# A change to a kernel

A Trainium2 kernel in Tile. Each change is traced through the code before it is run; then its result is given, and at the end why.

## The inputs

From the reference program:

~~~python
kernel_name = 'mk_decoder_postln_d1_seqx_r8_9e42a9'
~~~

The reference program's inputs, by name, type and shape:

~~~text
x: float32 [8, 128, 512]
ctx_4096: float32 [8, 128, 512]
L0_attn_scales_q: float32 [4, 4096]
L0_attn_scales_k: float32 [4, 1024]
L0_attn_scales_v: float32 [4, 1024]
L0_attn_scales_o: float32 [32, 512]
L0_attn_qw_q: int32 [512, 4096]
L0_attn_qw_k: int32 [512, 1024]
L0_attn_qw_v: int32 [512, 1024]
L0_attn_qw_o: int32 [4096, 512]
L0_xattn_Wq: float32 [512, 512]
L0_xattn_bq: float32 [512]
L0_xattn_Wk: float32 [512, 512]
L0_xattn_bk: float32 [512]
L0_xattn_Wv: float32 [512, 512]
L0_xattn_bv: float32 [512]
L0_ffn_weight: float32 [512, 512]
L0_ffn_lora_A: float32 [8, 512, 16]
L0_ffn_lora_B: float32 [8, 16, 512]
L0_ffn_gw1: float32 [32, 512]
L0_ffn_gb1: float32 [32]
L0_ffn_ln_gamma: float32 [32]
L0_ffn_ln_beta: float32 [32]
L0_ffn_gw2: float32 [8, 32]
L0_ffn_gb2: float32 [8]
~~~

## The kernel

This version passes the check below. Parts that the changes do not touch are left out, as marked.

~~~python
import math
from contextlib import ExitStack
import concourse.bass as bass
import concourse.tile as tile
from concourse import mybir
from concourse.bass import ts
from concourse.masks import make_causal_mask, make_identity
from concourse._compat import with_exitstack
F32 = mybir.dt.float32
F32R = mybir.dt.float32r
BF16 = mybir.dt.bfloat16
I32 = mybir.dt.int32
# ... lines 13 to 16 left out
P = 128
B, S, D = 8, 128, 512
N = B * S
KT = D // P
NH, NKV, HD = 32, 8, 128
REP = NH // NKV
COLS = (REP + 2) * HD
ZERO = 8.0
XH, XD = 16, 32
NE, R, TOPK = 8, 16, 2
GH = 4 * NE
FW = D + NE * R + GH
CAPACITY = int(3.0 * N / NE)
ALPHA = 1.0 / R
EPS = 1e-5
NEG = -1e30
HALF = 4
HN = HALF * S
LOAD = 10
# ... lines 36 to 41 stand in the diff
W_AT = (16, 17, 18, 23)
X_AT = (14, 15, 16, 17)
RAMP = 11
# ... lines 45 to 51 stand in the diff
SUM_ORDER = (0, 1, 2)
DIRECT = (6,)
FACTORS_AT = (1, 2)
WEIGH0_ON = 'vvgg'
WEIGH1_ON = 'vvgg'
LADD_AT = 4
GSUM_ON = 'g'
AV_SEQ = 'LAHXfNEJBWWhhGffKkfkMPWW'
GATES = ((0, 4, 'av'), (4, 2, 'sc'), (6, 1, 'po'), (7, 1, 'tr'))
# ... lines 61 to 63 left out
EVACUATE_ON = 'a'
LAST = (4, 5, 3, 0, 1, 2, 6, 7)
AGAIN = ((0, 'po'), (1, 'av'), (2, 'tr'))
END_SEQ = 'XefNPgfoTEfhGfOTfchusCfwppUUsFFfwpFDrFDfUrFDrFDFDFDDD'
SOFT_ON = 'v'
LOW_TURNS = ((0, 4, 'tr'), (4, 4, 'av'))
SPREADS = ((4, 2, 'v'), (0, 4, 'v'), (6, 2, 'g'))
WEIGHT_TURNS = ((0, 2, 'po'), (2, 4, 'av'), (6, 2, 'tr'))
# ... lines 72 to 78 stand in the diff
D_EXP = 3
D_NORM = 6
# ... lines 81 to 93 stand in the diff
S_EXP = 3
S_NORM = 7
# ... lines 96 to 105 stand in the diff
DELAYS = {
    "pl": (S_PL, D_PL),
    "cl": (S_CL, D_CL),
    "exp": (S_EXP, D_EXP),
    "norm": (S_NORM, D_NORM),
# ... lines 111 to 133 stand in the diff
def decoder_kernel(ctx: ExitStack, tc: tile.TileContext, a: dict, out: bass.AP):
    nc = tc.nc
    const = ctx.enter_context(tc.tile_pool(name="const", bufs=1))
    stat = ctx.enter_context(tc.tile_pool(name="stat", bufs=4))
    banks = ctx.enter_context(tc.tile_pool(name="banks", bufs=1, space=PSUM))
    def bank(tag, name, shape=(P, 512)):
        return banks.tile(
            list(shape), F32, tag=tag, name=name, bufs=BANKS[tag]
        )
    def pool(name, side="left", bufs=1):
        cm = tc.tile_pool(name=name, bufs=bufs, side=side)
        return cm, cm.__enter__()
    def close(cm):
# ... lines 147 to 162 stand in the diff
    def split(hi, lo, src, lo_engine=None):
        nc.scalar.copy(hi, src)
        (lo_engine or nc.vector).tensor_tensor(lo, src, f32(hi), ALU.subtract)
    def split2(hi, lo, src, n=1):
        nc.scalar.copy(hi, src)
        later(n, lambda: nc.vector.tensor_tensor(lo, src, f32(hi), ALU.subtract))
    def statistics(x, name, wait=0, aggregations=None, eps=None):
        st = stat.tile([P, 6], F32, tag="bn", name=f"bn_{name}")
# ... lines 171 to 173 left out
        def epsilon(engine):
            engine.tensor_scalar(rstd[:], mv[:, 1:2], EPS, None, ALU.add)
# ... lines 176 to 185 left out
        else:
            aggregations.append(aggregate)
        if aggregations is None:
            later(wait, power)
        else:
            aggregations.append(power)
        return mv, rstd
    def normalised(x, name):
# ... lines 194 to 198 left out
        nc.vector.tensor_scalar(rstd[:], mv[:, 1:2], EPS, None, ALU.add)
        nc.gpsimd.tensor_tensor(rstd[:], rstd[:], minus_half[:], ALU.pow)
        nmr = stat.tile([P, 1], F32, tag="nmr", name=f"nmr_{name}")
        nc.gpsimd.tensor_scalar(nmr[:], mv[:, 0:1], rstd[:], -1.0, ALU.mult, ALU.mult)
        return lambda: nc.scalar.activation(x, x, AF.Identity, scale=rstd[:], bias=nmr[:])
    def layernorm(dst, t, tag, wait=0):
        mv, rstd = statistics(acc[:, t, :], f"{tag}{t}", wait)
        return lambda: nc.vector.tensor_scalar(dst, acc[:, t, :], mv[:, 0:1], rstd[:], ALU.subtract, ALU.mult)
    delayed, slot, starting, instance = [], [0], [True], {}
    def later(n, f, projects=False):
        if slot[0] == 0 or n == 0:
            return f()
        delayed.append((slot[0] + n, f, projects))
    def delay(name):
        return DELAYS[name][0 if starting[0] else 1]
    def engine(name):
        n = instance[name] = instance.get(name, -1) + 1
        first = FIRST_ON[name]
        return nc.vector if (first[n] if n < len(first) else THEN_ON[name]) == "v" else nc.gpsimd
    def tick():
        slot[0] += 1
        due = sorted((d for d in delayed if d[0] <= slot[0]), key=lambda d: d[0])
        delayed[:] = [d for d in delayed if d[0] > slot[0]]
        for d in due:
            d[1]()
    def flush(of=(False, True)):
# ... lines 225 to 228 left out
    att_cm, att = pool("att")
    proj_cm, proj = pool("proj", "right")
    xp_cm, xp = pool("xp", "right")
    xh = xp.tile([P, KT, N], F32R, name="xh")
    xl = xp.tile([P, KT, N], F32R, name="xl")
    def load_qkv(g, w, kt):
        raw = proj.tile([P, COLS], I32, tag="raw", name=f"raw{g}_{kt}", bufs=3)
        nc.sync.dma_start(raw[:], a["qkv"][g, kt])
# ... lines 237 to 252 stand in the diff
        def whole(kt):
            if kt == 0:
                parts.append(bank("proj", f"ps{n}"))
            for i, (y, x) in enumerate(((w[:, kt, ts(j, HD)], xh), (w0_low(j)[:, kt, :], xh), (w[:, kt, ts(j, HD)], xl))):
                nc.tensor.matmul(
                    parts[0][:], y, x[:, kt, ts(hf, HN)], start=(kt == 0 and i == 0), stop=(kt == KT - 1 and i == 2)
                )
            if kt == KT - 1:
                nc.scalar.copy(dst, parts[0][:])
# ... lines 262 to 265 left out
        def group(kt):
            ps = bank("proj", f"ps{n}_{kt}")
            for i, x in enumerate((xh, xl)):
                nc.tensor.matmul(
                    ps[:], w[:, kt, ts(j, HD)], x[:, kt, ts(hf, HN)], start=(i == 0), stop=(i == 1)
                )
            sc = scales[:, g, j, kt : kt + 1]
            if kt == 0:
                p = proj.tile([P, HN], F32, tag="part", name=f"part{n}", bufs=4)
                nc.scalar.activation(p[:], ps[:], AF.Copy, scale=sc)
                parts.append(p)
            else:
                to = dst if kt == KT - 1 else parts[0][:]
                nc.vector.scalar_tensor_tensor(to, ps[:], sc, parts[0][:], ALU.mult, ALU.add)
# ... lines 280 to 282 left out
    def table(x):
        return x.unsqueeze(1).to_broadcast([P, HALF, S])
    def seqs(x):
        return x.rearrange("p (b s) -> p b s", b=HALF)
    def roped(g, hf, w, j, dst, m):
        n = f"{g}_{hf}_{j}"
        h = HD // 2
        x = proj.tile([P, HN], F32, tag="x", name=f"x{n}", bufs=3)
        def rope():
            sw = proj.tile([P, HN], F32, tag="sw", name=f"sw{n}", bufs=3)
            nc.sync.dma_start(sw[0:h], x[h:P])
            nc.sync.dma_start(sw[h:P], x[0:h])
            t = proj.tile([P, HN], F32, tag="t", name=f"t{n}", bufs=2)
            later(delay("cos"), lambda: engine("cos").tensor_tensor(seqs(t[:]), seqs(x[:]), table(cos_t[m]), ALU.mult), True)
# ... lines 297 to 322 stand in the diff
        for r in range(REP):
            nc.tensor.matmul(sc[:, r, :], t["q"][:, r, ts(j, S)], t["k"][:, ts(j, S)], start=True, stop=True)
        nmx = stat.tile([P, REP], F32, tag="nmx", name=f"nmx{n}")
        p = att.tile([P, REP, S], F32, tag="p", name=f"p{n}", bufs=LEAD + 1)
        for r in range(REP):
            nc.vector.tensor_tensor_reduce(
                out=p[:, r, :], in0=sc[:, r, :], in1=causal[:], scale=-1.0, scalar=3e38,
                op0=ALU.add, op1=ALU.min, accum_out=nmx[:, r : r + 1],
            )
        den = stat.tile([P, REP], F32, tag="den", name=f"den{n}")
        rden = stat.tile([P, REP], F32, tag="rden", name=f"rden{n}")
        def exponentials():
            for r in range(REP):
                nc.scalar.activation(
                    p[:, r, :], p[:, r, :], AF.Exp, scale=-1.0, bias=nmx[:, r : r + 1],
                    accum_out=den[:, r : r + 1],
                )
        def normalise():
            nc.vector.reciprocal(rden[:], den[:])
            nc.gpsimd.tensor_tensor(p[:], p[:], rden[:].unsqueeze(2).to_broadcast([P, REP, S]), ALU.mult)
        later(delay("exp"), exponentials)
        later(delay("norm"), normalise)
        return p
    def attention_turn(g, b, p):
        n = f"{g}_{b}"
# ... lines 348 to 393 stand in the diff
    def load_x(hf, k):
# ... lines 395 to 401 stand in the diff
    PIECES = [(slice(2 * i, 2 * i + 2), REP - 1, 2) for i in range(2)]
# ... lines 403 to 409 stand in the diff
        c = slice(j * HD, (j + m) * HD)
        nc.sync.dma_start(wraw[:, kts, c], wview[0][:, kts, c])
    def piece(x, n):
        return x.rearrange("p (k c) -> p k c", c=PIECES[n][2] * HD)
    def spread(n, tag):
        ps = bank(tag, f"spread{n}")[:, : sizes[n]]
        nc.tensor.matmul(ps, one_row, spread_w0[:1, starts[n] : starts[n + 1]], start=True, stop=True)
        return piece(ps, n)
    def load_spread(n0, n1):
        c = slice(starts[n0], starts[n1])
        nc.sync.dma_start(spread_w0[:, c], a["scales_first"][0, c].partition_broadcast(P))
    def scale_w0(n, scs):
        kts, j, m = PIECES[n]
        c = slice(j * HD, (j + m) * HD)
        x = piece(proj.tile([P, HN], F32, tag="part", name=f"scaled{n}", bufs=4)[:, : sizes[n]], n)
        nc.vector.scalar_tensor_tensor(x, wraw[:, kts, c], ZERO, scs, ALU.subtract, ALU.mult)
        nc.scalar.copy(w[:, kts, c], x)
        e = nc.vector if W0_ON[n] == "v" else nc.gpsimd
        if j + m <= REP:
            e.tensor_tensor(w0_q[:, kts, c], x, f32(w[:, kts, c]), ALU.subtract)
        else:
            for i in range(m):
                ci = slice(i * HD, (i + 1) * HD)
                e.tensor_tensor(w0_low(j + i)[:, kts, :], x[:, :, ci], f32(w[:, kts, ts(j + i, HD)]), ALU.subtract)
# ... lines 434 to 441 left out
    causal32 = proj.tile([P, P], F32, tag="x", name="causal32", bufs=3)
    make_causal_mask(nc, causal32, NEG)
    nc.vector.tensor_copy(causal[:], causal32[:])
    gw2 = const.tile([GH + 1, NE], F32, name="gw2")
    xb = {m: const.tile([P, KT], F32, name=f"xb{m}") for m in "kq"}
    rows = {"gb1": const.tile([P, GH], F32, name="row_gb1")}
    columns = {m: const.tile([GH, 1], F32, name=f"column_{m}") for m in ("gamma", "beta")}
    def load_small():
        nc.sync.dma_start(gw2[:], a["gw2T"])
        for m in "kq":
            nc.sync.dma_start(xb[m][:], a[f"b{m}T"])
        for m in columns:
            nc.sync.dma_start(columns[m][:], a[m])
# ... lines 455 to 477 stand in the diff
        bv_raw = att.tile([P, HN], F32, tag="k", name="bv_raw", bufs=2)[:2, :]
        nc.sync.dma_start(bv_raw, a["bv"].partition_broadcast(2))
        bias = kv.tile([2, D], F32R, name="bv_rows")
        both = kv.tile([2, P], F32R, name="both_rows")
        xk["cm"], work = pool("xwork", "right")
        c = xk["c"] = {
            m: [work.tile([P, HALF, KT, S], F32R, tag=f"c{m}{hf}", name=f"ctx{m}{hf}") for hf in range(2)] for m in "hl"
        }
        w = xk["w"]
        def bias_rows():
            nc.scalar.activation(both[:], ident[:2, :], AF.Copy, bias=1.0, scale=0.0)
            nc.scalar.copy(bias[:], bv_raw)
            nc.vector.tensor_tensor(bv_raw, bv_raw, f32(bias[:]), ALU.subtract)
            nc.vector.tensor_scalar(bias[:], f32(bias[:]), ident[:2, 0:1], None, ALU.mult)
            nc.vector.scalar_tensor_tensor(bias[:], bv_raw, ident[:2, 1:2], f32(bias[:]), ALU.mult, ALU.add)
        def context(hf, n):
            for kt in range(KT):
                x = (
                    c["h"][hf][:, :, kt, :],
                    c["l"][hf][:, :, kt, :],
                    seqs(xk[f"ctx{hf}"][:, kt, :]),
                    nc.gpsimd if kt % 2 else nc.vector,
                )
                later(n + 3 * kt, lambda x=x: split(*x))
        def keys(hf, o):
            half_c = {m: x[hf].rearrange("p b k s -> p k b s") for m, x in c.items()}
            def dst():
                if len(xk["kT"]) == hf:
                    xk["kT"].append(kv.tile([P, KT, HN], F32, tag=f"kT{hf}", name=f"xkT{hf}"))
                return xk["kT"][hf][:, o, :]
            return x_projection(dst, "k", w["k"], half_c, hf, o)
        def vals(t):
            bk = []
            hf, j = divmod(t, HALF)
            def part(kt):
                if kt == 0:
                    bk.append(bank("proj", f"pxv{t}"))
                for i, (x, y) in enumerate((("h", "h"), ("h", "l"), ("l", "h"))):
                    nc.tensor.matmul(
                        bk[0][:], c[x][hf][:, j, kt, :], w["v"][y][:, kt, :], start=(kt == 0 and i == 0), stop=False
                    )
                if kt == KT - 1:
                    nc.tensor.matmul(bk[0][:], both[:], bias[:], start=False, stop=True)
                    nc.scalar.copy(values_of(t), bk[0][:])
# ... lines 522 to 528 stand in the diff
                late.extend(keys(hf, o))
        for t in range(B):
            values_late.extend(vals(t))
        xk["work"], xk["kv"], xk["v"] = work, kv, []
# ... lines 533 to 539 stand in the diff
        bk = []
        def part(kt):
            if kt == 0:
                bk.append(bank("proj", f"px{m}{hf}_{o}"))
            ps = seqs(bk[0]) if m == "k" else bk[0]
            for i, (p, y) in enumerate((("h", "h"), ("h", "l"), ("l", "h"))):
                nc.tensor.matmul(
                    ps[:],
                    w[p][:, kt, ts(o, P)],
                    x[y][:, kt],
                    start=(kt == 0 and i == 0),
                    stop=(kt == KT - 1 and i == 2),
                )
            if kt == KT - 1:
                nc.scalar.activation(dst(), bk[0][:], AF.Identity, bias=xb[m][:, o : o + 1])
        return [lambda kt=kt: part(kt) for kt in range(KT)]
    qkv_w, o_w, halves = {0: w}, {0: wo}, {}
    def half(h):
        g, hf = divmod(h, 2)
        if g not in o_w:
            o_w[g] = new_o(g)
        return projections(g, hf, qkv_w[g], o_w[g])
    ctx.enter_context(tc.manual_schedule(engines=ORDERED))
    slot[0] = 1
    halves[0], units = half(0)
    probs = {}
    load_spread(last, last + 1)
    load_w0(last)
    load_x(1, 0)
    load_x(1, 1)
    scs = [spread(n, ("sc", "tr")[n]) for n in range(2)]
    scs += [piece(spread_w0[:, starts[n] : starts[n + 1]], n) for n in range(2, len(PIECES))]
    for n in range(2):
        scale_w0(n, scs[n])
    for kt in range(KT):
        split_x(0, kt)
    for i in range(2 * KT):
        units.pop(0)()
        tick()
        if i in W0_AT:
# ... lines 580 to 585 stand in the diff
    for i, u in enumerate(units, KT):
        tick()
# ... lines 588 to 594 stand in the diff
            b = PROBS_AT.index(i)
            probs[b] = attention_probs(0, b, halves[0])
        u()
        tick()
    units = more
    assert len(units) <= RAMP + WINDOW[3]
    turned, outs = {}, []
    steps = NKV * B
    def at(s):
        g, b = divmod(s, B)
        return g, b, halves[s // HALF]
    for s in range(steps):
        g, b, t = at(s)
        if s == STARTING:
            starting[0] = False
        w = (s + LEAD) % HALF
        if w == 0:
            h = (s + LEAD) // HALF + 1
            if h < 2 * NKV:
# ... lines 614 to 634 stand in the diff
        b0 = HALF - LEAD
        if b0 <= b < b0 + KT and g + 2 < NKV:
            if b == b0:
                qkv_w[g + 2] = new_qkv(g + 2)
            load_qkv(g + 2, qkv_w[g + 2], b - b0)
# ... lines 640 to 646 stand in the diff
            tick()
            if what == "p":
                done += 1
                n = len(now) * done // slots - len(now) * (done - 1) // slots
                start = len(now) * (done - 1) // slots
                for u in now[start : start + n]:
                    u()
            elif what == "T":
                turned[s] = attention_turn(g, b, probs.pop(s))
            elif what == "A":
# ... lines 657 to 668 stand in the diff
    e2_cm, e2 = pool("e2")
    xq_cm, xq = pool("xq")
    xr_cm, xr = pool("xr", "right")
    x1 = [
# ... lines 673 to 679 stand in the diff
        nc.sync.dma_start(raw[:], a["WqT"][ts(kt, P), :])
        return lambda: split(wq["h"][:, kt, :], wq["l"][:, kt, :], raw[:], nc.gpsimd)
    turn_n = [0]
    def other_bank(name, shape=(P, 512)):
        turn_n[0] += 1
        return bank(("sc", "tr", "av", "po")[turn_n[0] % 4], name, shape)
    def transposed(tr, t):
        for kt in range(KT):
            nc.tensor.transpose(tr[:, kt, :], acc[:, t, ts(kt, P)], ident[:])
        return tr
    wq_loads = []
    for t in range(B):
        n = VALUES_FIRST * (t + 1) // B - VALUES_FIRST * t // B
# ... lines 693 to 695 left out
        if wq_loads:
            wq_loads.pop(0)()
        if t < KT:
            wq_loads.append(load_wq(t))
        tr = transposed(other_bank(f"tr_x1{t}", (P, KT, S)), t)
        hf, c = t // HALF, ts(t % HALF, S)
        split(x1[hf]["h"][:, :, c], x1[hf]["l"][:, :, c], tr[:])
# ... lines 703 to 707 left out
    def scores_of(c):
        k = c // 4
        if k not in quads:
            memory = {4: (e2, "x1h"), 5: (e2, "x1l"), 6: (xk["work"], "cl0"), 7: (xk["work"], "cl1")}
            if k in memory:
                pl, tag = memory[k]
                quads[k] = pl.tile([P, 4, HALF, S], F32, tag=tag, name=f"E{k}")
            else:
                quads[k] = ep.tile([P, 4, HALF, S], F32, tag=f"E{k}", name=f"E{k}")
# ... lines 717 to 721 left out
    SIZES = (4,) * EARLY + LATE_GROUPS
    FIRST = [sum(SIZES[:i]) for i in range(GROUPS + 1)]
# ... lines 724 to 727 left out
    tops, lsum, sums, added, order, at_end = {}, [], {}, {}, list(SUM_ORDER), []
# ... lines 729 to 734 left out
    def add_up():
        while order and order[0] in sums:
            k = order[0]
            n, terms = sums[k]
# ... lines 739 to 777 left out
    def close_group(gi):
        c0, n = FIRST[gi], SIZES[gi]
        early, last = gi < EARLY, gi == GROUPS - 1
        direct = gi in DIRECT
        part = None if direct else ep.tile([P, HALF, S], F32, tag="part", name=f"part{gi}", bufs=1)
# ... lines 783 to 787 left out
        def add(i):
# ... lines 789 to 804 left out
        at = max(soft[1], soft[2])
# ... lines 806 to 841 left out
        for _ in range(POPS if chunk(hf, m, rg) >= 2 * XH - 4 else 1):
# ... lines 843 to 860 left out
    for hf in range(2):
# ... lines 862 to 879 left out
    fw = xk["work"].tile([P, KT, D], F32, tag="xwvh", name="fw")
    fg = fwp.tile([P, KT, FW - D], F32, name="fg")
    lb = fwp.tile([P, D], F32, name="lb")
    for kt in range(KT):
# ... lines 884 to 886 left out
    for kt in range(KT):
# ... lines 888 to 890 left out
    def open_ffn():
        nonlocal fp, tmp, h, hT, onehot, chosen, top, pr, rank, ones, orders, weights, earlier, minus_one
        cm, fp = pool("f")
        shared = xk["work"].tile([P, 2, B, S], F32, tag="ch1", name="tmp_hT")
# ... lines 895 to 909 left out
        weights = fp.tile([P, TOPK, B, NE], F32, name="weights")
# ... lines 911 to 918 left out
        of, other = (rank[:].unsqueeze(i).to_broadcast([P, NE, NE]) for i in (2, 1))
# ... lines 920 to 924 left out
    total = ep.tile([P, HALF, S], F32, tag="part", name="total", bufs=1)[:, : 1 + LATE, :]
# ... lines 926 to 931 left out
        hf, j = divmod(b, HALF)
# ... lines 933 to 939 left out
    def turn_x2(t):
        tr = transposed(bank("tr", f"tr_x2{t}", (P, KT, S)), t)
        x2f[t] = fp.tile([P, KT, S], F32, tag="x2f", name=f"x2f{t}", bufs=3)
        nc.scalar.copy(x2f[t][:], tr[:])
    def gate_in(t):
        ps = bank("av", f"pg{t}", (P, FW - D))
        for kt in range(KT):
# ... lines 947 to 952 left out
    def main_product(t, tag):
        def part(kt):
            if t not in outp:
                outp[t] = bank(tag, f"pf{t}")
            nc.tensor.matmul(
                outp[t][:], x2f[t][:, kt, :], fw[:, kt, :], start=(kt == 0), stop=False, skip_group_check=True
            )
        return [lambda kt=kt: part(kt) for kt in range(KT)]
    def gate_turn(t, n, tag):
        tr = bank(tag, f"trh{t}", (P, 4, S))
# ... lines 963 to 972 left out
    def gate_top(t, n, pg):
# ... lines 974 to 977 left out
        def choose(k):
            gates = second[:] if k else pg[:]
            oh, largest = onehot[:, k, t : t + n, :], top[:, k, t : t + n]
# ... lines 981 to 1001 left out
        def values():
            both = second[:]
            (nc.gpsimd if SOFT_ON == "g" else nc.vector).tensor_tensor(
                both, onehot[:, :, t, :], rank_tiles[0][:, 0].unsqueeze(1).to_broadcast([P, TOPK, NE]), ALU.mult
            )
            nc.vector.tensor_reduce(top[:, :, t], both, AX.X, ALU.add)
# ... lines 1008 to 1013 left out
    def gate_softmax(t, n):
        p0, p1 = (pr[:, k, t : t + n] for k in range(TOPK))
        engine = nc.gpsimd if t and SOFT_ON == "g" else nc.vector
# ... lines 1017 to 1038 left out
    def engine_of(m, on=WEIGH_ON):
# ... lines 1040 to 1047 left out
    x2f, apply, norm, fill, avs, pg = {}, {}, {}, [], {}, {}
    def cross_values(i):
        av = bank("sc", f"xav{i}", (P, KT, S))
        hf, j = divmod(i, HALF)
# ... lines 1052 to 1061 left out
        avs[i] = fwp.tile([P, KT, S], F32, tag="raw", name=f"avs{i}", bufs=KT)
        nc.scalar.copy(avs[i][:], av[:])
    def cross_residual(i):
        tr = bank("po", f"tr_av{i}", (P, KT, S))
        for m in range(KT):
            nc.tensor.transpose(tr[:, m, :], avs[i][:, m, :], ident[:])
        res = acc[:, i, :].rearrange("p (d h) -> p d h", h=XH)
        nc.vector.tensor_tensor(
            res, res, tr[:].rearrange("p m (g d) -> p d m g", g=4).rearrange("p d m g -> p d (m g)"), ALU.add
        )
        apply[i] = normalised(acc[:, i, :], f"x{i}")
    def evacuate(t):
        if EVACUATE_ON == "a":
            nc.scalar.copy(acc[:, t, :], outp.pop(t)[:])
        else:
            nc.vector.tensor_copy(acc[:, t, :], outp.pop(t)[:])
    def gate(k, what):
# ... lines 1079 to 1081 left out
        elif what == "H":
            pg[k] = gate_top(t, n, gate_out(t, n, tag))
        else:
            pg[k].pop(0)()
    def step(what, i, state):
        if what == "L" and i - 1 in apply:
            apply.pop(i - 1)()
        elif what == "W" and i + 2 < B:
            m = state["w"] = state.get("w", -1) + 1
            weigh(i + 2, m, engine_of(m))
        elif what == "A" and i < B:
            cross_values(i)
        elif what == "B" and i < B:
            cross_residual(i)
        elif what == "X" and i:
            turn_x2(i - 1)
        elif what == "P" and i:
            norm[i - 1] = gate_in(i - 1)
        elif what == "N" and norm:
            norm.pop(min(norm))()
        elif (what == "G" and i == GATE_IN) or (what in "Hh" and i == GATE_IN + 1):
            gate(0, what)
        elif what == "M" and i == B - 1:
            apply.pop(i)()
        elif what == "k" and i == B - 1:
            gate(1, "h")
        elif what in "JK" and i == B - 1:
            gate(1, "GH"["JK".index(what)])
        elif what == "E" and i in EVACUATE:
            evacuate(EVACUATE.index(i))
        elif what == "f" and fill:
            fill.pop(0)()
    for i in range(B):
        state = {}
        for what in AV_SEQ:
            step(what, i, state)
# ... lines 1118 to 1124 stand in the diff
    allowed = fp.tile([P, TOPK, NE], F32, name="allowed")
    counts = []
    def count():
        if not counts:
            gate(3, "h")
            counts.append(bank("tr", "pcount", (P, TOPK, NE)))
            nc.tensor.matmul(counts[0][:], ones[:], earlier[:], start=True, stop=False)
            for t in range(LATE_SOFT, B - 1):
                nc.tensor.matmul(counts[0][:], ones[:], onehot[:, :, t, :], start=False, stop=False)
            return
        pc, t = counts[0], B - 1
        nc.tensor.matmul(pc[:], ones[:], onehot[:, :, t, :], start=False, stop=True)
        nc.vector.tensor_scalar(allowed[:], pc[:], float(CAPACITY), ALPHA, ALU.is_le, ALU.mult)
    def weight(t, n):
        nc.vector.tensor_tensor(
            weights[:, :, t : t + n, :],
            chosen[:, :, t : t + n, :],
            allowed[:].unsqueeze(2).to_broadcast([P, TOPK, n, NE]),
            ALU.mult,
        )
    def spread_weight(t, n, on):
        x, y = (weights[:, k, t : t + n, :].unsqueeze(3).to_broadcast([P, n, NE, R]) for k in range(TOPK))
        (nc.gpsimd if on == "g" else nc.vector).tensor_tensor(spread_out[:, t : t + n], x, y, ALU.add)
    def turn_low(n, size, tag):
        tr = bank(tag, f"trt{n}", (P, size, S))
        for i in range(size):
            nc.tensor.transpose(tr[:, i, :], tmp[:, LAST[n + i], :], ident[:])
        nc.scalar.copy(lows[:, n : n + size, :], tr[:])
    def turn_weight(n, size, tag):
        tr = bank(tag, f"trw{n}", (P, size, S))
        for i in range(size):
            nc.tensor.transpose(tr[:, i, :], shared_low[:, 1, LAST[n + i], :], ident[:])
        nc.vector.tensor_tensor(allowed_low[:, n : n + size, :], lows[:, n : n + size, :], tr[:], ALU.mult)
    def again(t, tag):
        outp[t] = bank(tag, f"pa{t}")
        nc.tensor.matmul(outp[t][:], ident[:], acc[:, t, :], start=True, stop=False, skip_group_check=True)
    def finish(n):
        t = LAST[n]
        whole = t in outp
        ps = outp[t] if whole else bank("tr", f"pl{t}")
        nc.tensor.matmul(ps[:], allowed_low[:, n, :], lb[:], start=not whole, stop=True, skip_group_check=True)
        y = ps[:]
        if not whole:
            y = acc[:, t, :]
            nc.vector.tensor_tensor(y, y, ps[:], ALU.add)
        mine = []
        mv, rstd = statistics(y, f"f{t}", aggregations=mine, eps=nc.vector if n >= B - 2 else None)
        while aggregations:
            aggregations.pop(0)()
        if n % 3 == 0:
            o = fp.tile([P, D], F32, tag="x2f", name=f"o{t}", bufs=3)
        else:
            o = fwp.tile([P, D], F32, tag="raw", name=f"o{t}", bufs=KT)
# ... lines 1178 to 1196 left out
    ends, before, aggregations = list(range(B)), [], []
    for what in END_SEQ:
# ... lines 1199 to 1214 left out
        elif what in "go":
# ... lines 1216 to 1218 left out
        elif what in "eE":
# ... lines 1220 to 1222 left out
        elif what in "cC":
# ... lines 1224 to 1234 left out
        elif what == "U":
            weight_turns.pop(0)()
        elif what in "FQ":
            while LAST[ends[0]] == 7 and fill:
                fill.pop(0)()
            if more:
                assert LAST[ends[0]] not in [t for t, _ in AGAIN] or LAST[ends[0]] in outp
            before.append(finish(ends.pop(0)))
            while what == "F" and aggregations:
                aggregations.pop(0)()
        elif what == "D":
            while len(before) == 1 and aggregations:
                aggregations.pop(0)()
            before.pop(0)()
# ... lines 1249 to 1251 left out
    close(xk["cm"])
    close(xk["kvcm"])
    close(e2_cm)
def kernel(**inputs):
# ... lines 1256 to 1259 left out
    def flatT(x):
        return x.reshape(-1, x.shape[-1]).T
    inv_freq = (1.0 / np.float32(10000.0) ** (np.arange(0, HD, 2, dtype=np.float32) / np.float32(HD))).astype(
# ... lines 1263 to 1265 left out
    cos, sin = np.cos(freqs), np.sin(freqs)
    cos, sin = np.concatenate([cos, cos]), np.concatenate([-sin, sin])
    scale = np.float32(1.0 / math.sqrt(HD))
    def by_head(x, heads):
        x = x.reshape(-1, P, NKV, heads * HD)
        return x.transpose(2, 0, 1, 3)
    def scales_by_head(x, heads):
        return x.reshape(KT, NKV, heads, HD).transpose(3, 1, 2, 0)
    def first_scales():
        q, k, v = (i[f"L0_attn_scales_{m}"][:, : n * HD] for m, n in (("q", REP), ("k", 1), ("v", 1)))
        early = np.concatenate([q[:, (REP - 1) * HD :], k], axis=1)
        return np.concatenate([x.reshape(-1) for x in (early, q[:, : (REP - 1) * HD], v)])[None]
    laid_out = {
        "x": i["x"],
        "xT": flatT(i["x"]),
        "ctxT": flatT(i["ctx_4096"]),
        "tables": np.stack([cos, cos * scale, sin, sin * scale], axis=1),
        "qkv": np.concatenate(
            [by_head(i[f"L0_attn_qw_{m}"], n) for m, n in (("q", REP), ("k", 1), ("v", 1))], axis=3
        ),
        "scales_first": first_scales(),
        "scales_qkv": np.concatenate(
# ... lines 1288 to 1294 stand in the diff
        "bqT": i["L0_xattn_bq"].reshape(KT, P).T,
        "bkT": i["L0_xattn_bk"].reshape(KT, P).T,
        "bv": i["L0_xattn_bv"],
        "fw": np.concatenate(
            [
                i["L0_ffn_weight"].T,
                i["L0_ffn_lora_A"].transpose(1, 0, 2).reshape(D, NE * R),
                i["L0_ffn_gw1"].T,
# ... lines 1303 to 1305 left out
        "loraB": i["L0_ffn_lora_B"].reshape(NE * R, D),
# ... lines 1307 to 1317 left out
    out = nc.dram_tensor("out", (B, S, D), F32, kind="ExternalOutput").ap()
# ... lines 1319 to 1322 left out
~~~

## The check

Each version is built for the chip and then run in the instruction-level simulator with its race detector on. The run must end, and the outputs must be finite and agree with the reference within bounds. A version can fail by a data race, a semaphore race, a deadlock, NaN or inf, wrong values, a read of memory that it has not written, or a refusal by the build. The simulator fills memory that was never written with NaN and refuses most reads of bytes that still belong to an earlier tile. Tile gives a tile its slot at its first write; tiles of one tag take their slots in the order in which the code first writes them, while other ready work may be reordered; a deadlock over slots is found when the kernel is built.

## Change 1, to the kernel above

~~~diff
--- before.py
+++ after.py
@@ -36,6 +36,8 @@
 OTHERS = {mybir.EngineType.DVE, mybir.EngineType.Activation, mybir.EngineType.Pool}
 ORDERED = OTHERS | {mybir.EngineType.PE}
 LEAD = 2
+LATE_UNITS = 4
+ATT_END = 'OOKOOXKOOXKOOXKOOXKOOKOOKOOKKKKKXKXKXKXK'
 PROBS_AT = (24, 28)
 AHEAD = 12
 O_AT = (11, 13, 23, 25)
@@ -45,7 +47,7 @@
 XL_ON = 'gvgv'
 VALUES_FIRST = 12
 VALUES_AT = (3, 3, 3, 3, 3, 3, 2)
-SCORE_BANKS = ('sc', 'tr', 'av', 'po', 'proj', 'proj')
+SCORE_BANKS = ('sc', 'tr', 'av', 'po', 'out', 'proj')
 EARLY_AT = 8
 POPS = 2
 LATE_GROUPS = (4, 4)
@@ -72,7 +74,10 @@
 APPLY_ON = 'ppppppav'
 WEIGH_ON = 'vvgg'
 FIRST_WEIGHED = (2, 0, 3, 1)
-SEQUENCE = 'TppApOVpOpOp'
+SEQUENCE = 'TpOpApOVpOpOp'
+OUT_LANES = ('po', 'out')
+END_LANES = ('po', 'out', 'sc', 'av')
+TINY = 1e-25
 WINDOW = (8, 7, 6, 3)
 D_PL = 2
 D_CL = 3
@@ -81,13 +86,11 @@
 D_COS = 4
 D_SIN = 10
 D_Q = 10
-D_ACC = 0
+D_OUT = 1
 D_STAT = 3
 D_POW = 3
 D_APPLY = 8
 D_W = 6
-D_OH = 3
-D_OL = 6
 D_VT = 6
 S_PL = 3
 S_CL = 5
@@ -96,10 +99,8 @@
 S_COS = 3
 S_SIN = 10
 S_Q = 10
-S_ACC = 0
+S_OUT = 1
 S_W = 6
-S_OH = 3
-S_OL = 8
 S_VT = 6
 S_LOAD = 11
 STARTING = 1
@@ -111,23 +112,20 @@
     "cos": (S_COS, D_COS),
     "sin": (S_SIN, D_SIN),
     "q": (S_Q, D_Q),
-    "acc": (S_ACC, D_ACC),
+    "out": (S_OUT, D_OUT),
     "w": (S_W, D_W),
-    "oh": (S_OH, D_OH),
-    "ol": (S_OL, D_OL),
     "vt": (S_VT, D_VT),
     "load": (S_LOAD, LOAD),
 }
 FC = 'vvvvvvvvvv'
 FQ = 'vgggvggggv'
 FS = 'gvvvvvvvvv'
-FO = 'gggg'
 W0_ON = 'ggvgvgv'
 W0_AT = (1, 2, 3, 6, 7)
 XL0_ON = 'vvvg'
-FIRST_ON = {"cos": FC, "q": FQ, "sin": FS, "ol": FO}
-THEN_ON = {"cos": "v", "q": "g", "sin": "g", "ol": "g"}
-BANKS = {"proj": 4, "sc": 1, "tr": 1, "av": 1, "po": 1}
+FIRST_ON = {"cos": FC, "q": FQ, "sin": FS}
+THEN_ON = {"cos": "v", "q": "g", "sin": "g"}
+BANKS = {"proj": 3, "out": 1, "sc": 1, "tr": 1, "av": 1, "po": 1}
 def f32(ap):
     return ap.bitcast(F32)
 @with_exitstack
@@ -147,16 +145,18 @@
         cm.__exit__(None, None, None)
     ident = const.tile([P, P], F32, name="ident")
     make_identity(nc, ident)
-    acc = const.tile([P, B, D], F32, name="acc")
+    accT = const.tile([P, KT, N], F32, name="accT")
+    acc = None
     first = stat.tile([P, 1], F32, tag="first", name="first", bufs=1)
     causal = const.tile([P, P], BF16, name="causal")
     tables = const.tile([P, 4, S], F32, name="tables")
     cos_t = {m: tables[:, i, :] for i, m in enumerate("kq")}
     sin_t = {m: tables[:, 2 + i, :] for i, m in enumerate("kq")}
     scales = const.tile([P, NKV, REP + 2, KT], F32, name="scales")
+    ratios = const.tile([P, KT, NH], F32, name="ratios")
     minus_half = const.tile([P, 1], F32, name="minus_half")
     nc.gpsimd.memset(minus_half[:], -0.5)
-    row0 = acc[0:1].rearrange("p b d -> p (b d)")
+    row0 = accT[0:1].rearrange("p k n -> p (k n)")
     one_row = row0[:, KT * COLS : KT * COLS + P]
     nc.gpsimd.memset(one_row, 1.0)
     nc.scalar.activation(first[:], minus_half[:], AF.Exp)
@@ -237,16 +237,10 @@
         for i in range(2):
             c = ts(i, COLS // 2)
             later(delay("load") + delay("w") * i, lambda c=c: nc.scalar.activation(w[:, kt, c], raw[:, c], AF.Copy, bias=-ZERO), True)
-    def load_o(g, woh, wol, i):
+    def load_o(g, wo, i):
         raw = proj.tile([P, D], I32, tag="oraw", name=f"oraw{g}_{i}", bufs=2)
-        sc = proj.tile([P, D], F32, tag="osc", name=f"osc{g}_{i}", bufs=2)
         nc.sync.dma_start(raw[:], a["qw_o"][ts(g * REP + i, P), :])
-        nc.sync.dma_start(sc[:], a["scales_o"][g * REP + i, :].partition_broadcast(P))
-        w = proj.tile([P, D], F32, tag="ow", name=f"ow{g}_{i}", bufs=2)
-        hi, lo = woh[:, i, :], wol[:, i, :]
-        later(delay("load"), lambda: nc.vector.scalar_tensor_tensor(w[:], raw[:], ZERO, sc[:], ALU.subtract, ALU.mult), True)
-        later(delay("load") + delay("oh"), lambda: nc.scalar.copy(hi, w[:]), True)
-        later(delay("load") + delay("ol"), lambda: engine("ol").tensor_tensor(lo, w[:], f32(hi), ALU.subtract), True)
+        later(delay("load"), lambda: nc.scalar.activation(wo[:, i, :], raw[:], AF.Copy, bias=-ZERO), True)
     def projection(g, hf, w, j, dst, then=None):
         n = f"{g}_{hf}_{j}"
         parts = []
@@ -297,26 +291,25 @@
             later(delay("sin"), lambda: engine("sin").tensor_tensor(seqs(sw[:]), seqs(sw[:]), table(sin_t[m]), ALU.mult), True)
             later(delay("q"), lambda: engine("q").tensor_tensor(dst, t[:], sw[:], ALU.add), True)
         return projection(g, hf, w, j, x[:], rope)
-    def values(g, hf, w, vh, vl):
+    def values(g, hf, w, v):
         n = f"{g}_{hf}"
         x = proj.tile([P, HN], F32, tag="x", name=f"xv{n}", bufs=3)
         def turn():
             tr = bank("tr", f"trv{n}", (P, HALF, HD))
             for t in range(HALF):
                 nc.tensor.transpose(tr[:, t, :], x[:, ts(t, S)], ident[:])
-            split2(vh[:], vl[:], tr[:])
+            nc.scalar.copy(v[:], tr[:])
         return projection(g, hf, w, REP + 1, x[:], lambda: later(delay("vt"), turn, True))
     def projections(g, hf, w, wo):
         n = f"{g}_{hf}"
         q = att.tile([P, REP, HN], F32, tag="q", name=f"q{n}", bufs=2)
         k = att.tile([P, HN], F32, tag="k", name=f"k{n}", bufs=2)
-        vh = att.tile([P, HALF, HD], F32R, tag="vh", name=f"vh{n}", bufs=2)
-        vl = att.tile([P, HALF, HD], F32R, tag="vl", name=f"vl{n}", bufs=2)
+        v = att.tile([P, HALF, HD], F32, tag="v", name=f"v{n}", bufs=2)
         units = roped(g, hf, w, REP, k[:], "k")
         for r in (REP - 1, *range(REP - 1)):
             units += roped(g, hf, w, r, q[:, r, :], "q")
-        units += values(g, hf, w, vh, vl)
-        return {"q": q, "k": k, "vh": vh, "vl": vl, "wo": wo}, units
+        units += values(g, hf, w, v)
+        return {"q": q, "k": k, "v": v, "wo": wo}, units
     def attention_probs(g, b, t):
         j, n = b % HALF, f"{g}_{b}"
         sc = bank("sc", f"sc{n}", (P, REP, S))
@@ -348,46 +341,67 @@
         tr = bank("tr", f"tr{n}", (P, REP, S))
         for r in range(REP):
             nc.tensor.transpose(tr[:, r, :], p[:, r, :], ident[:])
-        ph = att.tile([P, REP, S], F32R, tag="ph", name=f"ph{n}", bufs=2)
-        pl = att.tile([P, REP, S], F32R, tag="pl", name=f"pl{n}", bufs=2)
-        split2(ph[:], pl[:], tr[:], delay("pl"))
-        return ph, pl
-    def attention_values(g, b, t, ph, pl):
+        pt = att.tile([P, REP, S], F32, tag="pt", name=f"pt{n}", bufs=2)
+        nc.scalar.copy(pt[:], tr[:])
+        return pt
+    def attention_values(g, b, t, pt):
         j, n = b % HALF, f"{g}_{b}"
         av = bank("av", f"av{n}", (P, REP, S))
-        terms = ((t["vh"], ph), (t["vl"], ph), (t["vh"], pl))
-        for i, (v, pt) in enumerate(terms):
-            nc.tensor.matmul(av[:], v[:, j, :], pt[:], start=(i == 0), stop=(i == 2))
-        ch = att.tile([P, REP, S], F32R, tag="ch", name=f"ch{n}", bufs=2)
-        cl = att.tile([P, REP, S], F32R, tag="cl", name=f"cl{n}", bufs=2)
-        split2(ch[:], cl[:], av[:], delay("cl"))
-        return ch, cl
-    def attention_out(g, b, t, ch, cl):
-        woh, wol = t["wo"]
-        po = []
-        def part(i, c, w):
-            if i == 0:
-                po.append(bank("po", f"po{g}_{b}"))
-            for r in range(REP):
+        nc.tensor.matmul(av[:], t["v"][:, j, :], pt[:], start=True, stop=True)
+        if j == 0:
+            for m in "hl":
+                t["c" + m] = att.tile([P, REP, HN], F32R, tag="c" + m, name=f"c{m}{n}", bufs=2)
+        split2(t["ch"][:, :, ts(j, S)], t["cl"][:, :, ts(j, S)], av[:], delay("cl"))
+    def scale_ratios():
+        sign, inverse = (proj.tile([P, KT, NH], F32, name=f"ratio{m}") for m in range(2))
+        nc.vector.tensor_scalar(sign[:], ratios[:], 0.0, 2.0, ALU.is_ge, ALU.mult)
+        nc.vector.tensor_scalar(sign[:], sign[:], -1.0, None, ALU.add)
+        nc.vector.tensor_scalar(ratios[:], ratios[:], 0.0, TINY, ALU.abs_max, ALU.max)
+        nc.vector.tensor_tensor(ratios[:], ratios[:], sign[:], ALU.mult)
+        nc.vector.reciprocal(inverse[:], ratios[:])
+        r, i = (x[:].rearrange("p k (g r) -> p k g r", r=REP) for x in (ratios, inverse))
+        for k in range(KT):
+            nc.vector.tensor_tensor(r[:, k, :, : REP - 1], r[:, k, :, : REP - 1], i[:, k, :, 1:], ALU.mult)
+    def attention_out(g, hf, t, lanes):
+        sums = {}
+        def part(c, r):
+            if r == 0:
+                sums[c] = bank(lanes[c % len(lanes)], f"po{g}_{hf}_{c}")
+            ps = sums[c]
+            for i, m in enumerate("hl"):
                 nc.tensor.matmul(
-                    po[0][:], c[:, r, :], w[:, r, :], start=(r == 0 and i == 0), stop=(r == REP - 1 and i == 2)
+                    ps[:], t["wo"][:, r, ts(c, P)], t["c" + m][:, r, :],
+                    start=(r == 0 and i == 0), stop=(i == 1), skip_group_check=True,
                 )
-            if i == 2:
-                later(delay("acc"), lambda: nc.vector.tensor_tensor(acc[:, b, :], acc[:, b, :], po[0][:], ALU.add))
-                if g == NKV - 1:
-                    n = delay("acc") + D_STAT
-                    def normalise():
-                        later(D_APPLY, layernorm(acc[:, b, :], b, "a", D_POW))
-                    later(n, normalise)
-        return [lambda i=i, c=c, w=w: part(i, c, w) for i, (c, w) in enumerate(((ch, woh), (ch, wol), (cl, woh)))]
+            sc = ratios[:, c, g * REP + r : g * REP + r + 1]
+            to = accT[:, c, ts(hf, HN)]
+            if r < REP - 1 and n > 2 and c % 2:
+                nc.vector.tensor_scalar(ps[:], ps[:], sc, None, ALU.mult)
+            elif r < REP - 1:
+                later(delay("out"), lambda: nc.scalar.activation(ps[:], ps[:], AF.Copy, scale=sc))
+            elif g == 0:
+                later(delay("out"), lambda: nc.scalar.activation(to, ps[:], AF.Copy, scale=sc))
+            else:
+                later(
+                    delay("out"),
+                    lambda: nc.vector.scalar_tensor_tensor(to, ps[:], sc, to, ALU.mult, ALU.add),
+                )
+        n = len(lanes)
+        return [lambda c=c, r=r: part(c, r) for c0 in range(0, KT, n) for r in range(REP) for c in range(c0, c0 + n)]
+    def turn_out(b, tag):
+        tr = bank(tag, f"tro{b}", (P, KT, P))
+        for c in range(KT):
+            nc.tensor.transpose(tr[:, c, :], accT[:, c, ts(b, S)], ident[:])
+        nc.vector.tensor_tensor(acc[:, b, :], acc[:, b, :], tr[:].rearrange("p k n -> p (k n)"), ALU.add)
+        later(D_STAT, lambda: later(D_APPLY, layernorm(acc[:, b, :], b, "a", D_POW)))
     def new_qkv(g):
         return proj.tile([P, KT, COLS], F32R, tag="w", name=f"w{g}", bufs=2)
     def new_o(g):
-        return tuple(att.tile([P, REP, D], F32R, tag=f"wo{m}", name=f"wo{m}{g}", bufs=2) for m in "hl")
+        return att.tile([P, REP, D], F32R, tag="wo", name=f"wo{g}", bufs=2)
     w, wo = new_qkv(0), new_o(0)
     wraw = proj.tile([P, KT, COLS], I32, tag="w", name="wraw", bufs=2)
     xraw = [
-        att.tile([P, KT, HN], F32, tag=tag, name=f"xraw{hf}", bufs=2) for hf, tag in enumerate(("q", "woh"))
+        att.tile([P, KT, HN], F32, tag=tag, name=f"xraw{hf}", bufs=2) for hf, tag in enumerate(("q", "wo"))
     ]
     xview = a["xT"].rearrange("(k p) n -> p k n", p=P)
     wview = a["qkv"].rearrange("g k p c -> g p k c")
@@ -395,7 +409,7 @@
         nc.sync.dma_start(xraw[hf][:, ts(k, 2), :], xview[:, ts(k, 2), ts(hf, HN)])
     def split_x(hf, kt):
         split(xh[:, kt, ts(hf, HN)], xl[:, kt, ts(hf, HN)], xraw[hf][:, kt, :], nc.gpsimd if (XL0_ON, XL_ON)[hf][kt] == "g" else None)
-    w0_q = att.tile([P, REP, D], F32R, tag="wol", name="w0_q", bufs=2)
+    w0_q = att.tile([P, REP, D], F32R, tag="ch", name="w0_q", bufs=2)
     w0_kv = proj.tile([P, KT, 2 * HD], F32R, name="w0_kv")
     def w0_low(j):
         return w0_q[:, :, ts(j, HD)] if j < REP else w0_kv[:, :, ts(j - REP, HD)]
@@ -403,7 +417,7 @@
     PIECES += [(slice(i, i + 1), 0, REP - 1) for i in range(KT)] + [(slice(0, KT), REP + 1, 1)]
     sizes = [(k.stop - k.start) * m * HD for k, _, m in PIECES]
     starts = [sum(sizes[:n]) for n in range(len(PIECES) + 1)]
-    spread_w0 = acc[:].rearrange("p b d -> p (b d)")
+    spread_w0 = accT[:].rearrange("p k n -> p (k n)")
     nc.sync.dma_start(spread_w0[:1, : starts[2]], a["scales_first"][:, : starts[2]])
     def load_w0(n):
         kts, j, m = PIECES[n]
@@ -455,23 +469,30 @@
         nc.sync.dma_start(rows["gb1"][:], a["gb1"].partition_broadcast(P))
     late, values_late = [], []
     xk = {"w": {}}
-    def stage(m, tag):
-        raw = xk["raw" + m] = att.tile([P, KT, D], F32, tag=tag, name=f"xwraw{m}", bufs=2)
+    def stage(m, pool, tag):
+        raw = xk["raw" + m] = pool.tile([P, KT, D], F32, tag=tag, name=f"xwraw{m}", bufs=2)
         nc.sync.dma_start(raw[:], a[f"W{m}T"].rearrange("(k p) n -> p k n", p=P))
-    def weights(m, work, n):
+    def weights(m, work, n, step, projects=False):
         w = xk["w"][m] = {p: work.tile([P, KT, D], F32R, tag=f"xw{m}{p}", name=f"xw{m}{p}") for p in "hl"}
         for kt in range(KT):
-            c = w["h"][:, kt, :], w["l"][:, kt, :], xk["raw" + m][:, kt, :], nc.gpsimd
-            later(n + 4 * kt, lambda c=c: split(*c))
+            later(
+                n + step * kt,
+                lambda kt=kt: split(w["h"][:, kt, :], w["l"][:, kt, :], xk["raw" + m][:, kt, :], nc.gpsimd),
+                projects,
+            )
     def open_keys():
         close(xp_cm)
         xk["wcm"], work = pool("xwk")
-        weights("k", work, 2)
+        weights("k", work, 1, 3, True)
         raw = xk["ctx0"] = att.tile([P, KT, HN], F32, tag="q", name="ctxraw0", bufs=2)
         nc.sync.dma_start(raw[:], a["ctxT"].rearrange("(k p) n -> p k n", p=P)[:, :, ts(0, HN)])
     def open_cross():
         close(proj_cm)
+        nonlocal acc
         xk["kvcm"], kv = pool("xkv", "right")
+        acc = kv.tile([P, B, D], F32, name="acc")
+        for b in range(B):
+            nc.sync.dma_start(acc[:, b, :], a["x"][b])
         xk["kT"] = [kv.tile([P, KT, HN], F32, tag=f"kT{hf}", name=f"xkT{hf}") for hf in range(1)]
         raw = xk["ctx1"] = kv.tile([P, KT, HN], F32, tag="kT1", name="ctxraw1")
         nc.sync.dma_start(raw[:], a["ctxT"].rearrange("(k p) n -> p k n", p=P)[:, :, ts(1, HN)])
@@ -522,7 +543,7 @@
             return [lambda kt=kt: part(kt) for kt in range(KT)]
         context(0, 1)
         context(1, 16)
-        weights("v", work, 26)
+        weights("v", work, 26, 4)
         later(44, bias_rows)
         for hf in range(2):
             for o in range(KT):
@@ -533,7 +554,7 @@
     def values_of(t):
         hf, j = divmod(t, HALF)
         if len(xk["v"]) == hf:
-            pl, tag = ((xk["kv"], "v"), (xk["work"], "ch0"))[hf]
+            pl, tag = ((e2, "v"), (xk["work"], "ch0"))[hf]
             xk["v"].append(pl.tile([P, HALF, D], F32, tag=tag, name=f"xv{hf}"))
         return xk["v"][hf][:, j, :]
     def x_projection(dst, m, w, x, hf, o):
@@ -580,6 +601,7 @@
             n = W0_AT.index(i) + 2
             scale_w0(n, scs[n])
     nc.sync.dma_start(scales[:], a["scales_qkv"])
+    nc.sync.dma_start(ratios[:], a["scales_o"])
     qkv_w[1] = new_qkv(1)
     halves[1], more = half(1)
     units, more = units + more[:AHEAD], more[AHEAD:]
@@ -588,7 +610,7 @@
         if i in X_AT:
             split_x(1, X_AT.index(i))
         if i in O_AT:
-            load_o(0, *wo, O_AT.index(i))
+            load_o(0, wo, O_AT.index(i))
         if i in W_AT:
             load_qkv(1, qkv_w[1], W_AT.index(i))
         if i in PROBS_AT:
@@ -614,21 +636,21 @@
                 halves[h], units = half(h)
             else:
                 units = []
-        if s < B // 2:
-            for i in range(2 * s, 2 * s + 2):
-                nc.sync.dma_start(acc[:, i, :], a["x"][i])
+        if s == 1:
+            scale_ratios()
         if s == B:
             load_small()
         if s == steps - 7:
-            stage("k", "woh")
-            stage("v", "wol")
+            stage("k", proj, "w")
         if s == steps - 6:
             open_keys()
         if s == steps - 5:
             flush((True,))
             open_cross()
+        if s == steps - 4:
+            stage("v", att, "wo")
         if not units and s >= steps - 4:
-            now, late = late[:8], late[8:]
+            now, late = late[:LATE_UNITS], late[LATE_UNITS:]
         else:
             n = WINDOW[w] if s else RAMP
             now, units = units[:n], units[n:]
@@ -640,7 +662,7 @@
         if b in (1, 2, 5, 7) and g + 1 < NKV:
             if g + 1 not in o_w:
                 o_w[g + 1] = new_o(g + 1)
-            load_o(g + 1, *o_w[g + 1], (1, 2, 5, 7).index(b))
+            load_o(g + 1, o_w[g + 1], (1, 2, 5, 7).index(b))
         slots = SEQUENCE.count("p")
         done = 0
         for i, what in enumerate(SEQUENCE):
@@ -657,12 +679,24 @@
                 if s + LEAD < steps:
                     probs[s + LEAD] = attention_probs(*at(s + LEAD))
             elif what == "V":
-                ctx_s = attention_values(g, b, t, *turned.pop(s))
+                attention_values(g, b, t, turned.pop(s))
             elif outs:
                 outs.pop(0)()
-        outs = attention_out(g, b, t, *ctx_s)
-    for u in outs:
-        u()
+        if b % HALF == HALF - 1:
+            outs += attention_out(g, b // HALF, t, OUT_LANES if s + 1 < steps else END_LANES)
+    ends = [0]
+    def turn_next():
+        turn_out(ends[0], "tr")
+        ends[0] += 1
+    for what in ATT_END:
+        tick()
+        if what == "O":
+            outs.pop(0)()
+        elif what == "K":
+            late.pop(0)()
+        else:
+            turn_next()
+    assert not outs and not late
     flush()
     close(xk["wcm"])
     close(att_cm)
@@ -673,7 +707,7 @@
         {m: p.tile([P, KT, HN], F32R, tag=f"x1{m}", name=f"x1{m}{hf}") for m in "hl"}
         for hf, p in enumerate((e2, xq))
     ]
-    qT = xq.tile([P, KT, N], F32, name="xqT")
+    qT = accT
     wq = {m: xq.tile([P, KT, D], F32R, name=f"xwq{m}") for m in "hl"}
     def load_wq(kt):
         raw = xr.tile([P, D], F32, tag="raw", name=f"xwraw{kt}", bufs=2)
@@ -1118,7 +1152,7 @@
         while fill:
             fill.pop(0)()
         if i:
-            fill.extend(main_product(i - 1, "proj"))
+            fill.extend(main_product(i - 1, "out" if i == 4 else "proj"))
     shared_low = ep.tile([P, 2, B, S], F32, tag="E0", name="low")
     lows, spread_out = shared_low[:, 0], shared_low[:, 1].rearrange("p t (e r) -> p t e r", r=R)
     allowed_low = ep.tile([P, B, S], F32, tag="E1", name="allowed_low")
@@ -1288,7 +1322,7 @@
             [scales_by_head(i[f"L0_attn_scales_{m}"], n) for m, n in (("q", REP), ("k", 1), ("v", 1))], axis=2
         ),
         "qw_o": i["L0_attn_qw_o"],
-        "scales_o": i["L0_attn_scales_o"],
+        "scales_o": i["L0_attn_scales_o"].reshape(NH, KT, P).transpose(2, 1, 0),
         "WqT": i["L0_xattn_Wq"].T,
         "WkT": i["L0_xattn_Wk"].T,
         "WvT": i["L0_xattn_Wv"].T,
~~~

### Trace

1. Hunks in order.
 - Constants: `LATE_UNITS`, `ATT_END`, `SEQUENCE` with four `O`, `OUT_LANES`, `END_LANES`, `TINY`, new delays.
 - `BANKS`: proj 3, out 1, the rest 1; `SCORE_BANKS` follows.
 - `acc` becomes `accT` in const; `ratios` is added.
 - `load_o` writes one F32R tile, tag "wo", by one ScalarE activation.
 - `values`, `attention_turn`, `attention_values`: F32 `v` and `pt`; `ch`/`cl` per half.
 - `scale_ratios`, new `attention_out` per half, `turn_out`.
 - `new_o` returns one tile, tag "wo", bufs 2; `xraw` 1 and `w0_q` move to tags "wo" and "ch".
 - `stage`, `weights`, `open_keys`, `open_cross`: pools and times; `acc` in `kv`.
 - `values_of`: e2 tag "v". Main loop, end loop, `qT = accT`, one `main_product` tag, host layout of `scales_o`.

2. PSUM banks: 3+1+1+1+1+1 = 8, the number the Trainium skill gives per partition. Closed.

3. Do the `ATT_END` counts match the lists? `O` occurs 16 times, `K` 16, `X` 8. One half gives KT*REP = 16 units. For half 14, pushed at the end of s=59 (b=3), the four `O` of s=60..63 pop exactly 16; half 15, pushed at s=63, leaves 16. `late` has 2*4*4 = 32 units, and 4 per step over s=60..63 leaves 16. `units` is empty from s=58 on, where h = 60//4+1 = 16 is not below 16. `assert not outs and not late` holds.

4. Is the scaled accumulation legal? Unit (c, 0) has `start=True`, ScalarE or VectorE multiplies the bank in place, and unit (c, 1) uses `start=False`. The Trainium skill (PSUM) states that ScalarE and VectorE writes leave the written bits alone, and that a later matmul without first_mm adds onto engine-written data where the bit is set. The first matmul set the bits over all 512 columns. The sum is ((P0·s0/s1 + P1)·s1/s2 + P2)·s2/s3 + P3, then times s3, which agrees with `r[:, k, :, : REP - 1] * i[:, k, :, 1:]`. The values close.

5. Who writes `ratios`? The DMA from `a["scales_o"]`, laid out as [P, KT, NH], precedes `scale_ratios` at s=1; the first use is at s=4. `accT` first serves `spread_w0` (3072 of 4096 columns), and g == 0 overwrites all four c for both halves. Closed.

6. Space around s=59, in bytes. const: 512+16384+256+2048+768+512 plus about 320 = 20800. stat: about 928. att: q 16384, k 4096, v 4096, p 6144, pt 4096, ch 16384, cl 16384, wo 16384 = 83968. xwk: 16384. kv: 16384+8192+8192+2048+512 = 35328. work: 32768+16384 = 49152. The sum is 206560 against about 208 KiB usable, as far as the printed tiles show. No refusal follows.

7. Slots of tag "ch" (two of 8 KiB): `w0_q`, then ch of half 0 at s=0, half 1 at s=4, half 2 at s=8. Half 1 needs `w0_q` back; its readers, the g=0 projections, are finished by s=1. Half 2 needs half 0 back; the units of half 0 are pushed at the end of s=3 and popped at s=4..7, and `V` of s=8 comes later. Closed.

8. Slots of tag "wo", also two. First writes in code order: `xraw1` (DMA), `wo0` (O_AT), `wo1` (s=1, after `xraw1` was last read by `split_x(1, 3)`), then `wo2`. When is `wo2` first written, and is `wo0` finished by then?
 - `load_o(g + 1, o_w[g + 1], (1, 2, 5, 7).index(b))` runs before the sequence of its step. For g=1, b=1 this is s=9. `later(delay("load"), ...)` with LOAD = 10 puts `nc.scalar.activation(wo[:, i, :], ...)` on the tenth tick, index 9 of s=9.
 - `wo0` is read by `attention_out(0, 1, ...)`, pushed by `if b % HALF == HALF - 1: outs += attention_out(...)` at the end of s=7 (g=0, b=7). Its 16 units go four per step: 0-3 at s=8, 4-7 at s=9, 8-11 at s=10, 12-15 at s=11.
 - At index 9 of s=9 the tick fires before the `O`, so units 6 to 15 are still to come, and all read `t["wo"][:, r, ts(c, P)]` of `wo0`.
 - `wo1` holds the other slot; its readers start at s=12. So `wo2` can only take the slot of `wo0`, which is released after its last accessor, the matmuls of unit 15 at s=11.

9. Can the activation simply wait while the others proceed? `ctx.enter_context(tc.manual_schedule(engines=ORDERED))` includes Activation and PE, so ScalarE work keeps its written order. Behind the waiting activation stands `nc.scalar.copy(pt[:], tr[:])` of the turn at s=10. The `attention_values` matmul of s=10, index 7, needs that `pt`, and on the ordered PE it stands before unit 10 (index 9) and everything up to unit 15. Unit 10, (c2, r1), also needs the ScalarE scaling that follows unit 8, likewise behind the activation. So ScalarE waits for PE's unit 15, PE waits for ScalarE's copy, and the copy waits behind ScalarE's activation. This is a cycle on every schedule.

10. Is the early load new as a hazard? Formerly `attention_out` was made for every b and popped in the following step, so the last reads of `wo0` fell in s=8 and the load at b=1 was safe. The change spreads those reads over b=0..3 but leaves `b in (1, 2, 5, 7)` and bufs=2 as they were. The same overlap returns for each later g below NKV - 1.

11. Remaining places.
 - `stage("v", att, "wo")` at s=60 comes after the last `wo6` unit at s=59, and `weights("v", work, 26, 4)` reads `xk["rawv"]` lazily at about s=61.
 - The `k` weights split at 1, 4, 7 and 10 ticks inside s=58, before `close(proj_cm)`.
 - `X` for b=0..3 reads accT of half 0, complete at index 12 of s=63; b=4..7 come after the last `O` plus several ticks.
 - The tag for the main product of t=7 lies in left-out lines, so the three-bank proj tag at the end is not judged.

12. Weighing: the arithmetic, counts, PSUM flags and space close. The slot cycle of tag "wo" is certain, since both orders are fixed by the code, and it is met when the kernel is scheduled, before anything executes. The forecast is a deadlock reported by the build, at the first write of `wo2`.

Verdict before the run: it deadlocks (chance of passing: 4 in 100).

### Result

The version deadlocked.

~~~text
DeadlockException: Deadlock detected!
Tile raw3_3_1530 (needed by I-1531, InstDMACopy from kernel.py::236) is waiting for a slot of tag 'raw' of pool 'proj' (bufs=3); all of that tag's slots are held by raw3_0_1256, raw3_1_1355, raw3_2_1441.
Tile oraw2_2_1532 (needed by I-1533, InstDMACopy from kernel.py::242) is waiting for a slot of tag 'oraw' of pool 'proj' (bufs=2); all of that tag's slots are held by oraw2_0_1186, oraw2_1_1258.
Tile wo2_1185 (needed by I-1232, InstActivation from kernel.py::243) is waiting for a slot of tag 'wo' of pool 'att' (bufs=2); all of that tag's slots are held by wo0_91, wo1_541.
Tile po0_1_2_1272 (needed by I-1273, InstMatmult from kernel.py::372) is waiting for a slot of tag 'po' of pool 'banks' (bufs=1); all of that tag's slots are held by po0_1_0_1115.
If the tiles on a line above must be live at the same time, raise bufs= for their tag or give some of them another tag.
  line 1353, in kernel: with tile.TileContext(nc) as tc:
~~~

## Trying a fix

Steps 8 to 10 found it: `wo2_1185`, wanted by the `InstActivation` at line 243, waits with `wo0_91` and `wo1_541` holding both slots of tag `wo`, and `po0_1_2_1272` waits for `po0_1_0_1115`, whose last scaling stands behind that activation on ScalarE.

~~~diff
--- before.py
+++ after.py
@@ -660,8 +660,8 @@
                 qkv_w[g + 2] = new_qkv(g + 2)
             load_qkv(g + 2, qkv_w[g + 2], b - b0)
-        if b in (1, 2, 5, 7) and g + 1 < NKV:
+        if b in (4, 5, 6, 7) and g + 1 < NKV:
             if g + 1 not in o_w:
                 o_w[g + 1] = new_o(g + 1)
-            load_o(g + 1, o_w[g + 1], (1, 2, 5, 7).index(b))
+            load_o(g + 1, o_w[g + 1], (4, 5, 6, 7).index(b))
         slots = SEQUENCE.count("p")
         done = 0
~~~

The first write of `wo2` moves to index 9 of s=12, after unit 15 at s=11, index 11, has read `wo0`. `wo1` is complete at s=7 and first read at s=12; the same distances hold for every later g. No tile grows, whereas a third 8192-byte slot would exceed the space of step 6. The remaining risk is a fault hidden behind this one: the staging of the cross weights, the PSUM tags at the end, or values. Chance of passing: 80 in 100.

The patched version was refused by the build.

~~~text
DOES NOT COMPILE: (TensorScalarPtr: I-534)Source Kernel "kernel:"File "kernel.py",line 359 [INTERNAL_ERROR] [NCC_IXCG864] ISA check failed
 6# 0x0000555899D3959B in bin/walrus_driver
[cut]
~~~

### A second try, on top of the first

The first fault is gone: no deadlock is reported, and the version reached code generation, where a fault hidden behind it shows. The text, cut after its stack, names `TensorScalarPtr: I-534` at line 359 and an ISA check. Counted from the hunk that starts at line 341, `def scale_ratios():` is line 355 and line 359 is `nc.vector.tensor_scalar(ratios[:], ratios[:], 0.0, TINY, ALU.abs_max, ALU.max)`, which change 1 added. It holds the only `abs_max` printed, so that operation, or its pairing with `max`, is the likely refusal; the message does not say which. A repair has to form max(|x|, `TINY`) without it. `sign` already holds +1 or -1, so x times `sign` is |x|; a single `max` gives the floor, and the existing product restores the sign.

~~~diff
--- before.py
+++ after.py
@@ -357,5 +357,6 @@
         nc.vector.tensor_scalar(sign[:], ratios[:], 0.0, 2.0, ALU.is_ge, ALU.mult)
         nc.vector.tensor_scalar(sign[:], sign[:], -1.0, None, ALU.add)
-        nc.vector.tensor_scalar(ratios[:], ratios[:], 0.0, TINY, ALU.abs_max, ALU.max)
+        nc.vector.tensor_tensor(ratios[:], ratios[:], sign[:], ALU.mult)
+        nc.vector.tensor_scalar(ratios[:], ratios[:], TINY, None, ALU.max)
         nc.vector.tensor_tensor(ratios[:], ratios[:], sign[:], ALU.mult)
         nc.vector.reciprocal(inverse[:], ratios[:])
~~~

The refused pair disappears, and multiplying by +1 or -1 is exact, so every ratio keeps its intended value; a zero of either sign becomes `TINY`. No tile is added, and one more VectorE instruction at s=1 changes no slot order. The remaining risk is that `max` itself was refused, or that values or a later race fail, since nothing has yet executed. Both scheduling and the slots have already passed once, which weighs in favour. Chance of passing: 86 in 100.

The patched version passed the check.

The pass confirms that both edits together suffice; it does not show whether `abs_max` or its pairing with `max` was refused. The patched version was not run on a chip. The patch cures both faults. It gives up loading `wo` over `b` from 1 to 7, with fewer steps between three of the four loads of each group and their first use; the sums per half and the ratios stay. The printed lines also allow `max` over the ratios and their negated copy.

## Why change 1 failed

The builder's rule makes the wait: a tile takes its slot at its first write, and with `bufs=2`, while the previous group's tile still holds the other slot, that write must wait for the last read of the tile two groups back. The wait becomes a deadlock because the write sits on the ordered ScalarE and the reads still to come need ScalarE work that stands behind it. Before the change those reads ended in s=8, ahead of the load.

The second fault is one of encoding: an operation in the build's vocabulary must also pass the ISA check of its instruction. That check runs at code generation, which a version that deadlocks while being scheduled never reaches. The lines that formed the ratios were new, so no earlier version had tested them.

On a chip. The build stops while the instructions are being ordered, so no program exists and nothing reaches a chip.

The trace in hindsight. Steps 8 and 9 decided the case, and step 10 rightly set the lengthened reads against the unchanged load times. Step 9 took its PE stop from the missing `pt` at index 7 of s=10 and from unit 10. That chain also exists, but the message shows an earlier stop, at unit 8 (index 2 of s=10), waiting for the "po" bank, which the trace did not follow.

Steps 4 and 5 weighed the values and the order of `scale_ratios` and did not ask whether each of its instructions can be encoded, so the refusal stayed hidden until the deadlock was gone. The points in steps 3, 4, 6 and 11 are not contradicted by the patched version, which passed; it leaves their lines alone apart from that one instruction. Step 11 left the proj tag open because its lines are left out.

To carry over. When a change spreads a weight tile's reads over more steps, recount when the last read falls against the first write of the tile due to reuse its slot. If that write sits on an ordered engine, check whether the remaining reads need later work from that same engine. A deadlock can hide a refusal at code generation, so check the operations of new instructions as well.
